# A change to a kernel

A Trainium2 kernel in Tile. Each change is traced through the code before it is run; then its result is given, and at the end why.

## The inputs

From the reference program:

~~~python
kernel_name = 'mk_cond_resid_d1_seqx_r4_d36b50'
def setup_inputs(seed: int=0):
    np.random.seed(seed)
    _w = jnp.asarray
    def _rec_inputs():
        import jax
        import jax.numpy as jnp
        _rk = jax.random.key(seed)
        x = -0.0005207 + 1.001 * jax.random.normal(jax.random.fold_in(_rk, 1), (8, 512, 256), jnp.float32)
        _lenS = 512 - jax.random.randint(jax.random.fold_in(_rk, 7), (8,), 0, max(1, 512 // 4) + 1, jnp.int32)
        _lenS2 = 512 - jax.random.randint(jax.random.fold_in(_rk, 8), (8,), 0, max(1, 512 // 4) + 1, jnp.int32)
        fside_Bx8_0 = jax.random.uniform(jax.random.fold_in(_rk, 11), (8, 8), jnp.float32, 0.0, 0.556406)
        condB_sharedgateprob = jax.random.uniform(jax.random.fold_in(_rk, 12), (8,), jnp.float32, 0.0, 0.794948)
        return (x, fside_Bx8_0, condB_sharedgateprob)
    x, fside_Bx8_0, condB_sharedgateprob = _rec_inputs()
    def _L0_cond_setup():
        import jax, jax.numpy as jnp
        import numpy as np
        E, B, S, D, F = (8, 2, 256, 256, 1024)
        key = jax.random.key(seed)
        ks = jax.random.split(key, 9)
        sc_d = 1.0 / np.sqrt(D)
        sc_f = 1.0 / np.sqrt(F)
        hidden_states = jax.random.normal(ks[0], (B, S, D), dtype=jnp.float32)
        gating_probs = jax.nn.softmax(jax.random.normal(ks[1], (B, E), dtype=jnp.float32), axis=-1)
        shared_gate_prob = jax.nn.sigmoid(jax.random.normal(ks[2], (B, 1), dtype=jnp.float32))
        Wg = jax.random.normal(ks[3], (E, D, F), dtype=jnp.float32) * sc_d
        Wu = jax.random.normal(ks[4], (E, D, F), dtype=jnp.float32) * sc_d
        Wd = jax.random.normal(ks[5], (E, F, D), dtype=jnp.float32) * sc_f
        Sg = jax.random.normal(ks[6], (D, F), dtype=jnp.float32) * sc_d
        Su = jax.random.normal(ks[7], (D, F), dtype=jnp.float32) * sc_d
        Sd = jax.random.normal(ks[8], (F, D), dtype=jnp.float32) * sc_f
        return {'hidden_states': hidden_states, 'gating_probs': gating_probs, 'shared_gate_prob': shared_gate_prob, 'Wg': Wg, 'Wu': Wu, 'Wd': Wd, 'Sg': Sg, 'Su': Su, 'Sd': Sd}
    _L0_cond_all = _L0_cond_setup()
    _L0_cond_in = {k: v for k, v in _L0_cond_all.items() if k in ('Wg', 'Wu', 'Wd', 'Sg', 'Su', 'Sd')}
    del _L0_cond_all
    return {'x': x, 'fside_Bx8_0': fside_Bx8_0, 'condB_sharedgateprob': condB_sharedgateprob, 'L0_cond_Wg': _L0_cond_in['Wg'], 'L0_cond_Wu': _L0_cond_in['Wu'], 'L0_cond_Wd': _L0_cond_in['Wd'], 'L0_cond_Sg': _L0_cond_in['Sg'], 'L0_cond_Su': _L0_cond_in['Su'], 'L0_cond_Sd': _L0_cond_in['Sd']}
~~~

## The kernel

This version passes the check below.

~~~python
from contextlib import ExitStack
from functools import partial
import concourse.bass as bass
import concourse.tile as tile
from concourse import mybir
from concourse.bass import ts
from concourse.masks import make_identity
from concourse._compat import with_exitstack
F32 = mybir.dt.float32
AF = mybir.ActivationFunctionType
ALU = mybir.AluOpType
PSUM = bass.MemoryType.PSUM
@with_exitstack
def kernel_body(
    ctx: ExitStack,
    tc: tile.TileContext,
    x: bass.AP,
    gates: bass.AP,
    shared_gate: bass.AP,
    Wg: bass.AP,
    Wu: bass.AP,
    Wd: bass.AP,
    Sg: bass.AP,
    Su: bass.AP,
    Sd: bass.AP,
    out: bass.AP,
):
    nc = tc.nc
    B, S, D = x.shape
    E, _, F = Wg.shape
    P = 128
    NT = S // P
    NE = E + 1
    NI = 4
    GRP = F // (NI * P)
    NH = B // NI
    CI = (0.0, 1.0, -1.0, 2.0)
    PAIRS = ((1, 0), (0, 2), (3, 0), (1, 2), (3, 1), (3, 2))
    OWN = (0, 1, 2, 3)
    SWAPPED = 5
    const = ctx.enter_context(tc.tile_pool(name="const", bufs=1))
    wpool = ctx.enter_context(tc.tile_pool(name="w", bufs=5))
    atpool = ctx.enter_context(tc.tile_pool(name="at", bufs=3))
    upool = ctx.enter_context(tc.tile_pool(name="u", bufs=3))
    xpool = ctx.enter_context(tc.tile_pool(name="xp", bufs=4))
    vpool = ctx.enter_context(tc.tile_pool(name="v", bufs=3))
    bpool = ctx.enter_context(tc.tile_pool(name="b", bufs=2))
    ppool = ctx.enter_context(tc.tile_pool(name="p", bufs=6))
    ddpool = ctx.enter_context(tc.tile_pool(name="dd", bufs=8))
    hpool = ctx.enter_context(tc.tile_pool(name="h", bufs=11))
    sumpool = ctx.enter_context(tc.tile_pool(name="sum", bufs=8))
    tpool = ctx.enter_context(tc.tile_pool(name="t", bufs=2))
    apool = ctx.enter_context(tc.tile_pool(name="ap", bufs=1))
    zpool = ctx.enter_context(tc.tile_pool(name="z", bufs=6))
    spool = ctx.enter_context(tc.tile_pool(name="s", bufs=4))
    dpool = ctx.enter_context(tc.tile_pool(name="d", bufs=2))
    iopool = ctx.enter_context(tc.tile_pool(name="io", bufs=2))
    dram = ctx.enter_context(
        tc.tile_pool(name="dram", bufs=1, space=bass.MemoryType.DRAM)
    )
    ps_g = ctx.enter_context(tc.tile_pool(name="ps_g", bufs=3, space=PSUM))
    ps_o = ctx.enter_context(tc.tile_pool(name="ps_o", bufs=1, space=PSUM))
    ident = const.tile([P, P], F32, name="ident")
    make_identity(nc, ident)
    gp = nc.gpsimd
    ve = nc.vector
    def weights(e):
        return (Wg[e], Wu[e], Wd[e]) if e < E else (Sg, Su, Sd)
    coef = const.tile([P, NE, B], F32, name="coef")
    gt = const.tile([P, B, E], F32, name="gt")
    sgt = const.tile([P, B], F32, name="sgt")
    def load_gates():
        nc.scalar.dma_start(
            gt.rearrange("p b e -> p (b e)"),
            gates.rearrange("b e -> (b e)").partition_broadcast(P),
        )
        nc.scalar.dma_start(sgt, shared_gate.partition_broadcast(P))
    def make_coef():
        rest = const.tile([P, B], F32, name="rest")
        gp.tensor_scalar(rest, sgt, -1.0, 1.0, ALU.mult, ALU.add)
        for e in range(E):
            gp.tensor_tensor(coef[:, e, :], gt[:, :, e], rest, ALU.mult)
        gp.tensor_copy(coef[:, E, :], sgt)
    def issue_after(later, *first):
        for at in first:
            tc.add_manual_dep(
                later.ins,
                at.ins.name,
                mybir.DependencyInfo(
                    mybir.DependencyClass.NoSync, mybir.DependencyReason.DATA
                ),
                reason="issue order",
            )
    scratch = {}
    backs = {}
    outgoing = []
    carry_on = {}
    xhub = {}
    xdram = {}
    recent = {}
    latest_h = []
    turned = [False, False]
    po_next = [0]
    held = [False, False]
    def new_po(name, turns=False):
        k = po_next[0]
        if held[k]:
            k = 1 - k
        if not turns:
            po_next[0] = 1 - k
        return ps_o.tile([P, S], F32, tag=f"po{k}", name=name), k
    def load_rows(pool, tag, b):
        rows = []
        for c in range(2):
            if pool is not xpool:
                t = pool.tile([P, 2, D], F32, tag=tag, name=f"xin{b}_{c}")
            elif c == 0:
                both = pool.tile([P, NT, D], F32, tag=tag, name=f"xin{b}")
            if pool is xpool:
                t = both[:, 2 * c : 2 * c + 2]
            nc.sync.dma_start(
                t, x[b].rearrange("(p t) d -> p t d", t=NT)[:, 2 * c : 2 * c + 2, :]
            )
            rows.append(t)
        return rows
    def squares(a, b, q):
        return a[b].rearrange("s (k q d) -> q s k d", k=2, d=32)[q]
    def load_turned(to, b):
        at = x[b].rearrange("(c r t) d -> r t c d", r=32, t=NT)
        for k in (1, 0):
            for q in range(4):
                nc.sync.dma_start(
                    to[k][ts(q, 32)].rearrange("r (t c d) -> r t c d", t=NT, d=32),
                    at[:, :, :, ts(4 * k + q, 32)],
                )
    def first_products(u, rows):
        xt = xhub[0, 0] = xpool.tile([P, 2, S], F32, tag="x", name="x0_0")
        banks = []
        for k in range(2):
            pt, n = new_po(f"ptx0_0_{k}")
            turned[n] = True
            banks.append(pt)
        for m in range(2):
            u.bank[0, 0, m] = new_bank(u, m, "c00")
        def half(t, c):
            return t.rearrange("d (l t h) -> d l t h", l=4, h=32)[:, :, 2 * c : 2 * c + 2]
        def bring(c, k):
            at = banks[k].rearrange("d (l t h) -> d t h l", l=4, h=32)
            for t in range(2):
                nc.tensor.transpose(at[:, 2 * c + t], rows[c][:, t, ts(k, P)], ident)
            (nc.scalar.copy if k else ve.tensor_copy)(half(xt[:, k], c), half(banks[k], c))
        def product(c, m):
            nc.tensor.matmul(
                half(u.bank[0, 0, m], c), u.raw[0][:, m, 0], half(xt[:, 0], c),
                start=c == 0, stop=True, skip_group_check=True,
            )
        bring(0, 0)
        bring(0, 1)
        product(0, 0)
        bring(1, 0)
        product(0, 1)
        bring(1, 1)
        product(1, 0)
        product(1, 1)
    def turn_x(h, rows):
        for i in range(1, NI):
            xt = xpool.tile([P, 2, S], F32, tag="x", name=f"x{h}_{i}")
            for n_, k in enumerate((1, 0)):
                pt, n = new_po(f"ptx{h}_{i}_{k}")
                at = pt.rearrange("d (l t h) -> d t h l", l=4, h=32)
                for t in range(NT):
                    nc.tensor.transpose(at[:, t], rows[i][t // 2][:, t % 2, ts(k, P)], ident)
                turned[n] = True
                if k == 1:
                    nc.scalar.copy(xt[:, 1], pt)
                else:
                    made = ve.scalar_tensor_tensor(
                        xt[:, 0], xt[:, 1], -CI[i], pt, ALU.mult, ALU.add
                    )
                    first_order(units[0], made, "x", i)
                if n_ == 1:
                    xhub[h, i] = xt
                yield
    def prepare(h):
        def tile_of(name):
            return iopool.tile([P, 2, S], F32, tag="io", name=f"{name}{h}")
        for i in range(NI):
            to = xdram[h, i] = dram.tile([P, 2, S], F32, tag=f"xd{h}_{i}", name=f"xd{h}_{i}")
            rows = [
                zpool.tile([P, S], F32, tag="z", name=f"xin{i}_{k}_{h}") for k in range(2)
            ]
            load_turned(rows, NI * h + i)
            yield
            yield
            both = tile_of(f"xt{i}_")
            for k in (1, 0):
                ve.transpose(both[:, k], rows[k])
                if k == 0 and CI[i] != 0.0:
                    ve.scalar_tensor_tensor(
                        both[:, 0], both[:, 1], -CI[i], both[:, 0], ALU.mult, ALU.add
                    )
                yield
            yield
            for k in (1, 0):
                nc.sync.dma_start(to[:, k], both[:, k])
            yield
        for p, (i, j) in enumerate(PAIRS):
            d = CI[i] - CI[j]
            to = dram.tile([P, 3, S], F32, tag=f"xs{h}_{p}", name=f"xs{h}_{p}")
            at = {}
            for n in (i, j):
                at[n] = tile_of(f"f{p}_{n}_")
                issue_after(nc.sync.dma_start(at[n], xdram[h, n]), *recent.values())
            yield
            yield
            v, B_i, B_j = at[i][:, 0], at[i][:, 1], at[j][:, 1]
            gp.tensor_tensor(v, v, at[j][:, 0], ALU.subtract)
            if d != 1.0:
                gp.tensor_scalar(v, v, 1.0 / d, 0.0, ALU.mult, ALU.add)
            yield
            gp.tensor_tensor(B_j, v, B_j, ALU.add)
            yield
            gp.tensor_tensor(B_i, v, B_i, ALU.add)
            yield
            yield
            yield
            for k, made in enumerate((v, B_j, B_i)):
                nc.sync.dma_start(to[:, k], made)
            scratch[h, p] = to
            yield
    def load_x(h, i):
        xhub[h, i] = xpool.tile([P, 2, S], F32, tag="x", name=f"x{h}_{i}")
        nc.sync.dma_start(xhub[h, i], xdram[h, i])
    BEHIND = {
        ("b", 3): ("h", 2, 0),
        ("b", 0): ("x", 2), ("v", 1): ("P", 2), ("h", 2): ("P", 3), ("v", 2): ("other", 0, 1),
        ("b", 1): ("add", 0, 0), ("other", 1, 0): ("add", 0, 0), ("h", 3): ("v", 2), ("v", 3): ("X", 0), ("v", 4): ("X", 1), ("v", 5): ("add", 3, 0),
    }
    def first_order(u, made, *what):
        if u.n == 0:
            u.issued[what] = made
            for late, early in BEHIND.items():
                if what in (late, early) and late in u.issued and early in u.issued:
                    issue_after(u.issued[late], u.issued[early])
    def scale_difference(u):
        while u.unscaled:
            v, s = u.unscaled.pop(0)
            nc.scalar.mul(v, v, s)
    def x_difference(u, p):
        i, j = PAIRS[p]
        v = vpool.tile([P, S], F32, tag="v", name=f"v{u.name}_{p}")
        if (u.h, p) not in scratch:
            d = CI[i] - CI[j]
            made = ve.tensor_sub(v, xhub[u.h, i][:, 0], xhub[u.h, j][:, 0])
            first_order(u, made, "v", p)
            if d != 1.0:
                u.unscaled.append((v, 1.0 / d))
                if p < 3:
                    scale_difference(u)
        else:
            recent["v"] = nc.sync.dma_start(v, scratch[u.h, p][:, 0])
        u.V[p] = v
    def x_sums(u, p):
        i, j = PAIRS[p]
        v = u.V[p]
        b = bpool.tile([P, 2, S], F32, tag="b", name=f"b{u.name}_{p}")
        if (u.h, p) not in scratch:
            first_order(u, ve.tensor_add(b[:, 0], v, xhub[u.h, j][:, 1]), "b", p)
            gp.tensor_tensor(b[:, 1], v, xhub[u.h, i][:, 1], ALU.add)
            scratch[u.h, p] = dram.tile(
                [P, 3, S], F32, tag=f"xs{u.h}_{p}", name=f"xs{u.h}_{p}"
            )
            u.store.append((scratch[u.h, p], v, b))
        else:
            recent["b"] = nc.sync.dma_start(b, scratch[u.h, p][:, 1:3])
        u.VB[p] = b
    def store_forms(u):
        for to, v, b in u.store:
            nc.sync.dma_start(to[:, 0], v)
            nc.sync.dma_start(to[:, 1:3], b)
        u.store = []
    def touch_banks():
        banks = [
            pool.tile([P, S], F32, tag=tag, name=f"touch{tag}{k}")
            for pool, tag, n in ((ps_g, "g0", 3), (ps_g, "g1", 3), (ps_o, "po0", 1), (ps_o, "po1", 1))
            for k in range(n)
        ][:-1]
        zero = zpool.tile([P, 2 * S], mybir.dt.bfloat16, tag="z", name="zero")[:, :P]
        ve.memset(zero, 0.0)
        warm = const.tile([P, 1], F32, name="warm")
        nc.scalar.activation(warm, ident[:, 0:1], AF.Silu)
        for bank in banks:
            nc.tensor.matmul(
                bank.rearrange("p (n f) -> p n f", f=P), zero,
                zero.unsqueeze(1).to_broadcast([P, S // P, P]), start=True, stop=True,
            )
    class Unit:
        pass
    units = []
    for h in range(NH):
        for e in range(NE):
            for g in range(GRP):
                u = Unit()
                u.n, u.h, u.e, u.g = len(units), h, e, g
                u.opens = e == 0 and g == 0
                u.closes = e == NE - 1 and g == GRP - 1
                u.name = f"{h}_{e}_{g}"
                u.raw, u.at, u.U, u.W, u.V, u.VB = {}, {}, {}, {}, {}, {}
                u.Ps, u.Ds, u.f, u.bank, u.h_ = {}, {}, {}, {}, {}
                u.sg, u.rows, u.cols, u.X, u.store = {}, {}, {}, {}, []
                u.sums, u.puts, u.unscaled = [], (), []
                u.ad, u.Ud, u.Wd = {}, {}, {}
                u.issued = {}
                units.append(u)
    def load_w(u, i, queue=nc.sync):
        if i not in u.raw:
            u.raw[i] = wpool.tile([P, 2, 2, P], F32, tag="w", name=f"w{u.name}_{i}")
        t = u.raw[i]
        for m in range(2):
            queue.dma_start(
                t[:, m],
                weights(u.e)[m][:, ts(NI * u.g + i, P)].rearrange(
                    "(k p) f -> p k f", p=P
                ),
            )
    def make_at(u, i):
        raw = u.raw[i]
        if CI[i] == 0.0:
            u.at[i] = raw[:, :, 1]
            return
        t = atpool.tile([P, 2, P], F32, tag="at", name=f"at{u.name}_{i}")
        at_of(t, CI[i], raw[:, :, 0], raw[:, :, 1])
        u.at[i] = t
    def at_of(t, c, a, A):
        if c == -1.0:
            gp.tensor_tensor(t, A, a, ALU.subtract)
        else:
            gp.tensor_tensor(t, a, A, ALU.add)
            if c == 2.0:
                gp.tensor_tensor(t, t, a, ALU.add)
    def w_difference(u, p):
        i, j = PAIRS[p]
        U = upool.tile([P, 2, P], F32, tag="u", name=f"u{u.name}_{p}")
        gp.tensor_tensor(U, u.at[i], u.at[j], ALU.subtract)
        u.U[p] = U
    def w_sums(u, p):
        i, j = PAIRS[p]
        d = CI[i] - CI[j]
        W = bpool.tile([P, 2, 2, P], F32, tag="wb", name=f"wb{u.name}_{p}")
        a = [u.raw[k][:, :, 0] for k in (i, j)]
        if d != 1.0:
            for r in range(2):
                nc.scalar.mul(W[:, r], a[r], d)
                a[r] = W[:, r]
        gp.tensor_tensor(W[:, 0], u.U[p], a[0], ALU.subtract)
        gp.tensor_tensor(W[:, 1], a[1], u.U[p], ALU.subtract)
        u.W[p] = W
    def load_d(u):
        t = dpool.tile([P, NI, D], F32, tag="wd", name=f"wd{u.name}")
        r0 = NI * u.g * P
        nc.sync.dma_start(
            t, weights(u.e)[2][r0 : r0 + NI * P].rearrange("(c p) d -> p c d", p=P)
        )
        u.raw_d = t
    def make_ad(u):
        a, A = u.raw_d[:, :, 0:P], u.raw_d[:, :, P : 2 * P]
        t = dpool.tile([P, NI - 1, P], F32, tag="ad", name=f"ad{u.name}")
        for i in range(NI):
            u.ad[i] = A[:, i]
            if CI[i] != 0.0:
                u.ad[i] = t[:, i - 1]
                at_of(u.ad[i], CI[i], a[:, i], A[:, i])
        u.a2 = dpool.tile([P, NI, P], F32, tag="a2", name=f"a2{u.name}", bufs=1)
        gp.tensor_scalar(u.a2, a, 2.0, 0.0, ALU.mult, ALU.add)
    def d_forms(u, p):
        i, j = PAIRS[p]
        lo, hi = min(i, j), max(i, j)
        U = upool.tile([P, P], F32, tag="ud", name=f"ud{u.name}_{p}", bufs=6)
        gp.tensor_tensor(U, u.ad[i], u.ad[j], ALU.subtract)
        W = upool.tile([P, 2, P], F32, tag="wd", name=f"wd{u.name}_{p}", bufs=6)
        at, d = U.unsqueeze(1).to_broadcast([P, 2, P]), CI[i] - CI[j]
        for c, a in ((2.0, u.a2), (1.0, u.raw_d)):
            if d >= c:
                gp.tensor_tensor(W, at, a[:, lo : hi + 1 : hi - lo, 0:P], ALU.subtract)
                at, d = W, d - c
        u.Ud[p] = U
        u.Wd[p] = {lo: W[:, 0], hi: W[:, 1]}
    def new_bank(u, m, name, spare=False):
        if spare and u.n == 0:
            turned[m] = False
            return ps_o.tile([P, S], F32, tag=f"po{m}", name=f"{name}{m}_{u.name}")
        return ps_g.tile([P, S], F32, tag=f"g{m}", name=f"{name}{m}_{u.name}")
    def finish(u, m, i, j, bank):
        if m == 0:
            s = spool.tile([P, S], F32, tag="sg", name=f"sg{i}{j}_{u.name}")
            nc.scalar.activation(s, bank, AF.Silu)
            u.sg[i, j] = s
        else:
            b = NI * u.h + j
            t = hpool.tile([P, S], F32, tag="h", name=f"h{i}{j}_{u.name}")
            made = ve.scalar_tensor_tensor(
                t, u.sg[i, j], coef[:, u.e, b : b + 1], bank, ALU.mult, ALU.mult
            )
            latest_h[:] = u, made
            first_order(u, made, *(("h", i) if i == j else ("h", i, j)))
            u.h_[i, j] = t
    def P_step(u, i, m):
        if (i, i, m) not in u.bank:
            bank = u.bank[i, i, m] = new_bank(u, m, f"c{i}{i}", i == 3)
            nc.tensor.matmul(
                bank, u.raw[i][:, m, 0], xhub[u.h, i][:, 0], start=True, stop=True
            )
        bank = u.bank[i, i, m]
        if i < 3:
            t = ppool.tile([P, S], F32, tag="p", name=f"P{i}{m}_{u.name}")
            nc.scalar.copy(t, bank)
            u.Ps[i, m] = t
        for p, (k, j) in enumerate(PAIRS):
            if max(k, j) == i:
                o = u.Ps[min(k, j), m]
                t = o
                if i < 3:
                    t = zpool.tile([P, S], F32, tag="z", name=f"f{k}{j}{m}_{u.name}")
                made = ve.tensor_sub(t, o, bank) if k == i else ve.tensor_sub(t, bank, o)
                if (i, m) == (3, 0) and u.n:
                    issue_after(made, *units[u.n - 1].puts)
                u.f[p, m] = t
                if (m, j, k) in ((1, 2, 1), (1, 1, 2), (1, 3, 2), (1, 2, 3)):
                    first_order(u, made, "P", i)
    def Q_step(u, i, m):
        bank = u.bank[i, i, m]
        nc.tensor.matmul(
            bank, u.at[i][:, m], xhub[u.h, i][:, 1],
            start=False, stop=True, skip_group_check=True,
        )
        t = ddpool.tile([P, S], F32, tag="dd", name=f"D{i}{m}_{u.name}")
        u.Ds[i, m] = t
        if u.n == 0 and m == 1:
            nc.scalar.copy(t, bank)
        finish(u, m, i, i, bank)
        if u.n or m == 0:
            nc.scalar.copy(t, bank)
    def seed(u, p):
        i, j = PAIRS[p]
        for m in range(2):
            u.bank[j, i, m] = new_bank(u, m, f"c{j}{i}")
            nc.scalar.copy(u.bank[j, i, m], u.f[p, m])
    def R1_step(u, p, m):
        i, j = PAIRS[p]
        bank = u.bank[j, i, m]
        nc.tensor.matmul(
            bank, u.U[p][:, m], u.V[p], start=False, stop=True, skip_group_check=True
        )
        other = new_bank(u, m, f"c{i}{j}")
        u.bank[i, j, m] = other
        made = ve.tensor_sub(other, u.Ds[j, m], bank)
        first_order(u, made, "other", p, m)
        if m == 0:
            issue_after(made, *u.puts)
    def R_step(u, p, m, r):
        i, j = PAIRS[p] if r == 0 else PAIRS[p][::-1]
        bank = u.bank[i, j, m]
        nc.tensor.matmul(
            bank, u.W[p][:, r, m], u.VB[p][:, r],
            start=False, stop=True, skip_group_check=True,
        )
        if r == 1:
            first_order(u, ve.tensor_add(bank, bank, u.Ds[j, m]), "add", p, m)
        finish(u, m, i, j, bank)
    def h_sums(u, p):
        i, j = PAIRS[p]
        if u.n + 1 == len(units):
            return
        u.X[p] = tpool.tile([P, S], F32, tag="t", name=f"X{p}_{u.name}")
        made = (gp if closes(u) and p in (1, 2, 3, 4) else ve).tensor_tensor(
            u.X[p], u.h_[j, i], u.h_[i, j], ALU.subtract
        )
        first_order(u, made, "X", p)
        for k, l in ((i, j), (j, i)):
            for which, n in (("rows", k), ("cols", l)):
                u.sums.append((which, n, (k, l)))
    def add_sum(u):
        which, n, at = u.sums.pop(0)
        sums = getattr(u, which)
        first = n not in sums
        if first:
            sums[n] = sumpool.tile([P, S], F32, tag="sum", name=f"{which}{n}_{u.name}")
        gp.tensor_tensor(sums[n], u.h_[n, n] if first else sums[n], u.h_[at], ALU.add)
    def flush_sums(u, which, n):
        while any(w == which and k == n for w, k, _ in u.sums):
            add_sum(u)
    def closes(u):
        return u.n + (2 if u.h + 1 == NH else 1) == len(units) * (u.h + 1) // NH
    def down(u, acc):
        def tile_of(key):
            acc[key] = apool.tile(
                [P, S], F32, tag=f"acc{key[0]}{key[1]}", name=f"acc{key[0]}{key[1]}_{u.h}"
            )
            return acc[key]
        def put(key, bank, s):
            if key not in acc:
                if s == 1.0:
                    nc.scalar.copy(tile_of(key), bank)
                else:
                    nc.scalar.mul(tile_of(key), bank, s)
            elif s == 1.0:
                return ve.tensor_add(acc[key], bank, acc[key])
            elif s == -1.0:
                return ve.tensor_sub(acc[key], acc[key], bank)
            else:
                return ve.scalar_tensor_tensor(acc[key], bank, s, acc[key], ALU.mult, ALU.add)
        def seeded(key, w, b):
            po, k = new_po(f"{key[0]}{key[1]}_{u.name}")
            full = key in acc and not turned[k]
            turned[k] = False
            if full:
                nc.scalar.copy(po, acc[key])
            nc.tensor.matmul(
                po, w, b, start=not full, stop=True, skip_group_check=full
            )
            return po, full
        def carried(key, w, b):
            po, full = seeded(key, w, b)
            if full:
                nc.scalar.copy(acc[key], po)
            else:
                put(key, po, 1.0)
            return po if full else acc[key]
        def carried_with(key, w, b, half, s):
            po, full = seeded(key, w, b)
            assert full
            ve.scalar_tensor_tensor(
                acc[key], xhub[u.h, key[1]][:, half], s, po, ALU.mult, ALU.add
            )
        def single(key, w, b):
            po, k = new_po(f"{key[0]}{key[1]}_{u.name}")
            turned[k] = False
            nc.tensor.matmul(po, w, b, start=True, stop=True)
            return po, k
        def pair(p):
            i, j = PAIRS[p]
            d = CI[i] - CI[j]
            def first():
                A, k = single(("r", p), u.Wd[p][i], u.h_[i, j])
                put(("B", j), A, 1.0)
                held[k] = True
                return A, k
            def second():
                args = u.Wd[p][j], u.h_[j, i]
                if p in OWN and not closes(u):
                    carried(("S", p), *args)
                    return
                if p in OWN:
                    o, full = seeded(("S", p), *args)
                    if not full:
                        ve.tensor_add(o, o, acc["S", p])
                else:
                    o, _ = single(("s", p), *args)
                put(("B", i), o, -1.0)
                put(("V", p), o, -1.0)
            if closes(u) and p < SWAPPED:
                second()
                yield
                A, k = first()
            else:
                A, k = first()
                yield
                second()
            yield
            nc.tensor.matmul(
                A, u.Ud[p], u.X[p], start=False, stop=True, skip_group_check=True
            )
            if closes(u):
                made = ve.tensor_add(A, A, acc["V", p])
                if latest_h[0] is u:
                    issue_after(made, latest_h[1])
                u.puts = put(("b", i), A, 1.0 / d), put(("b", j), A, -1.0 / d)
            else:
                put(("V", p), A, 1.0)
            held[k] = False
            po_next[0] = 1 - k
            yield
        done = {}
        for what in (0, 1, 2, 3, 4, "p0", "q0", 5, "q1", "p1", "q2", "p2", "q3", "p3"):
            if isinstance(what, int):
                yield from pair(what)
                continue
            i = int(what[1])
            extra = carry_on.get(u.n)
            if extra is not None and extra[0] == what:
                flush_sums(u, "rows" if what[0] == "p" else "cols", i)
                if what[0] == "p":
                    key, w, b = ("b", i), u.raw_d[:, i, 0:P], u.rows[i]
                else:
                    key, w, b = ("B", i), u.ad[i], u.cols[i]
                carried_with(key, w, b, *extra[1:])
            elif what[0] == "p":
                flush_sums(u, "rows", i)
                done[what] = carried(("b", i), u.raw_d[:, i, 0:P], u.rows[i])
            else:
                flush_sums(u, "cols", i)
                po, _ = single(("q", i), u.ad[i], u.cols[i])
                put(("B", i), po, 1.0)
                done[what] = po
            if closes(u) and f"p{i}" in done and f"q{i}" in done:
                if CI[i] != 0.0:
                    put(("B", i), done[f"p{i}"], -CI[i])
                for r in (0, 1):
                    ends[u.h, i, r] = acc["bB"[r], i]
            yield
    BACK = [(0, 1), (0, 0), (2, 1), (2, 0), (1, 1), (1, 0), (3, 1), (3, 0)]
    def turn_back(h, i, r):
        if i not in backs:
            backs[i] = iopool.tile([P, S // 32, 2, 32], F32, tag="io", name=f"to{h}_{i}")
        t = backs[i]
        ve.transpose(t[:, :, r], ends.pop((h, i, r)).rearrange("p (c d) -> p c d", d=32))
        if (i, 1 - r) not in BACK[BACK.index((i, r)):]:
            for q in range(4):
                outgoing.append((squares(out, NI * h + i, q), t[ts(q, 32)]))
    last_rows = {}
    tails = {}
    ended = {}
    end_rows = {}
    def end_step(kind, i):
        b = NI * (NH - 1) + i
        if kind == "turn":
            t = iopool.tile([P, 2, S], F32, tag="io", name=f"end{i}")
            for r in range(2):
                ve.transpose(t[:, r], ends.pop((NH - 1, i, r)))
            ended[i] = t
        elif kind == "store":
            to = end_rows[i] = dram.tile([S, D], F32, tag=f"end{i}", name=f"endrows{i}")
            at = to.rearrange("(c r t) d -> r t c d", r=32, t=NT)
            for r in range(2):
                for q in range(4):
                    outgoing.append((
                        at[:, :, :, ts(4 * r + q, 32)],
                        ended[i][ts(q, 32), r].rearrange("r (t c d) -> r t c d", t=NT, d=32),
                    ))
        elif kind == "x":
            last_rows[i] = load_rows(xpool, "x", b)
        elif kind == "load":
            at = end_rows[i].rearrange("(p t) d -> p t d", t=NT)
            end_rows[i] = []
            for c in range(2):
                t = sumpool.tile([P, 2, D], F32, tag="sum", name=f"endin{i}_{c}")
                nc.sync.dma_start(t, at[:, 2 * c : 2 * c + 2])
                end_rows[i].append(t)
        else:
            for xr, t in zip(last_rows[i], end_rows[i]):
                gp.tensor_tensor(xr, xr, t, ALU.add)
    def tail(u, i, j, c, *only):
        final = j == NI - 1 and c == 1
        for t in only or range(2):
            first = (j, c, t) not in tails
            if first and t and not final:
                first, tails[j, c, t] = False, tails[j, c, 0]
            elif first:
                pool, tag = (ps_g, f"g{c}") if j == 2 or final and t else (ps_o, f"po{c}")
                tails[j, c, t] = pool.tile([P, 2, D], F32, tag=tag, name=f"tail{j}_{c}_{t}")
            nc.tensor.matmul(
                tails[j, c, t][:, t], u.h_[i, j][:, ts(2 * c + t, P)], u.raw_d[:, i],
                start=first, stop=True, skip_group_check=True,
            )
    def store_rows(j, c, *only):
        b = NI * (NH - 1) + j
        xr = last_rows[j][c]
        for t in only or (slice(0, 2),):
            ve.tensor_add(xr[:, t], tails[j, c, only[0] if only else 0][:, t], xr[:, t])
            at = out[b].rearrange("(p c t) d -> p c t d", c=2, t=2)[:, c]
            nc.sync.dma_start(at[:, t], xr[:, t])
    def hub_steps(u):
        steps = "Q00 Q01 P10 P11 P20 P21 Q10 Q11 Q20 Q21 P30 P31 R00 "
        last = "R01 Q30 S10 Q31" if u.n == 0 else "Q30 R01 Q31"
        for what in (steps + last).split():
            yield what[0], int(what[1]), int(what[2])
    def gate_up(u, nxt):
        def differences(p):
            x_difference(u, p)
            w_difference(u, p)
        def sums(p):
            x_sums(u, p)
            w_sums(u, p)
        for p, make in ((0, w_difference), (0, w_sums), (1, w_difference), (1, w_sums)):
            if u.n != 1 or (p, make) != (1, w_sums):
                make(u, p)
        if u.n == 1:
            for _ in range(2):
                add_sum(units[0])
        if u.n:
            make_at(u, 3)
        if u.n != 1:
            w_difference(u, 2)
        ahead = ((0, x_difference), (0, x_sums), (1, x_difference), (1, x_sums), (2, x_difference))
        if u.n:
            for p, make in ahead:
                make(u, p)
        step = 0
        for kind, i, m in hub_steps(u):
            if (kind, i, m) == ("P", 3, 0) and u.n or (kind, i, m) == ("Q", 1, 0) and u.n == 0:
                seed(u, 0)
            if (kind, i, m) == ("P", 3, 0) and u.n == 0:
                seed(u, 1)
            if kind == "Q":
                Q_step(u, i, m)
                if u.n == 0 and (i, m) == (3, 1):
                    for p, make in ahead[3:]:
                        make(u, p)
            elif kind == "P":
                P_step(u, i, m)
                if u.n == 0 and m == 1 and i in (1, 3):
                    for p, make in ahead[:2] if i == 1 else ahead[2:3]:
                        make(u, p)
            else:
                R1_step(u, 0 if kind == "R" else 1, m)
            step += 1
            if u.n == 1 and step == 4:
                w_difference(u, 2)
                w_sums(u, 1)
            at = range(10, 16) if u.n in LATE_FORMS else range(3, 14, 2)
            if step == at[0] - 1 and u.n and nxt is not None:
                make_ad(u)
            if step in at and u.n and nxt is not None:
                d_forms(u, at.index(step))
            yield
        if u.n == 0:
            make_ad(u)
            for p in range(2):
                d_forms(u, p)
        for p in range(len(PAIRS)):
            last = p + 1 == len(PAIRS)
            if p + 3 < len(PAIRS):
                (differences if u.n else partial(w_difference, u))(p + 3)
            if nxt is not None:
                if p >= 2:
                    load_w(nxt, p - 2)
                    if p < 5:
                        make_at(nxt, p - 2)
            store_forms(u)
            if p == 5 and nxt is not None:
                load_d(nxt)
            if not last and u.n:
                seed(u, p + 1)
            for m in range(2):
                if not last and (u.n or p or m):
                    R1_step(u, p + 1, m)
                elif last and nxt is not None:
                    P_step(nxt, 0, m)
                if u.n or p or m:
                    yield
                for r in range(2):
                    R_step(u, p, m, r)
                    if m == 1 and r == 1:
                        h_sums(u, p)
                        if u.n == 0 and p + 2 < len(PAIRS):
                            seed(u, p + 2)
                        if p + 2 < len(PAIRS):
                            sums(p + 2)
                        if u.n == 0 and p + 2 < len(PAIRS):
                            d_forms(u, p + 2)
                        if u.n == 0 and p < 2:
                            x_difference(u, p + 3)
                    if u.n == 0 and (p, m, r) == (3, 0, 1):
                        x_difference(u, 5)
                    if (p, m, r) in ((1, 0, 0), (3, 1, 0)):
                        scale_difference(u)
                    yield
    HUB = "GGD" * 8
    BLOCK = "GGDGGDGGD"
    CROWDED = "GGD" * 6 + "GDGGGD"
    ORDER = HUB + BLOCK * 6
    OPENING = CROWDED + BLOCK * 6
    FIRST = "TGGTGGTGG" + "G" * 16 + BLOCK * 5
    LAST = CROWDED + BLOCK + "GGXGGXGGX" * 5 + "X" * 19
    TAILS = [
        tuple(int(n) for n in what)
        for what in (
            "000 100 001 101 200 201 300 301 110 111 010 011 210 211 310 311 "
            "220 020 120 221 021 121 330 030 130 331 320 321 031 230 1310 2310 1311 2311"
        ).split()
    ]
    END_STEPS = {
        7: (("turn", 0), ("store", 0)), 16: (("turn", 1), ("store", 1)), 18: (("x", 0),),
        20: (("turn", 2), ("store", 2), ("x", 1)), 22: (("load", 0), ("x", 2)),
        24: (("turn", 3), ("store", 3), ("x", 3)), 28: (("add", 0),), 30: (("load", 1),),
        34: (("add", 1),), 37: (("load", 2),), 40: (("add", 2),), 44: (("load", 3),),
        47: (("add", 3),),
    }
    for i in range(NI):
        c = CI[i]
        for what, half, s in (("p", 0, 1.0), ("q", 1, 1.0 + c * c), ("p", 1, c), ("q", 0, c)):
            if s != 0.0:
                carry_on[3 + len(carry_on)] = f"{what}{i}", half, s
    TAKE = 22
    LATE_FORMS = (1, len(units) // NH, len(units) // NH + 1)
    ends = {}
    since_close = 1000
    AHEAD_AT = (8, 11, 14, 17, 20)
    BACK_AT = (6,10,11,13,15,18,20,23)
    HAND = {mybir.EngineType.PE, mybir.EngineType.Pool}
    by_hand = ExitStack()
    by_hand.enter_context(tc.manual_schedule(engines=HAND))
    first_by_hand = ExitStack()
    first_by_hand.enter_context(
        tc.manual_schedule(engines={mybir.EngineType.Activation})
    )
    load_w(units[0], 0, nc.scalar)
    load_gates()
    touch_banks()
    loaded = []
    for i in range(NI):
        loaded.append(load_rows(hpool, "h", i))
        if i:
            load_w(units[0], i)
    turning = turn_x(0, loaded)
    first_products(units[0], loaded[0])
    for m in range(2):
        P_step(units[0], 0, m)
    load_d(units[0])
    make_coef()
    for i in range(NI):
        make_at(units[0], i)
    behind, acc, ahead = iter(()), {}, prepare(1)
    for u in units:
        final = u.closes
        if u.opens and u.h:
            since_close = 0
        nxt = units[u.n + 1] if u.n + 1 < len(units) else None
        g = gate_up(u, nxt)
        nG = nD = 0
        for what in FIRST if u.n == 0 else LAST if nxt is None else OPENING if u.opens else ORDER:
            if what == "G":
                if nG == TAKE:
                    for _ in behind:
                        pass
                    if u.opens:
                        acc = {}
                    behind = down(u, acc) if nxt is not None else iter(())
                if final and nxt is not None and nG in (18, 21, 24, 27):
                    load_x(u.h + 1, (nG - 18) // 3)
                if nxt is None:
                    for what_, i in END_STEPS.get(nG, ()):
                        end_step(what_, i)
                if outgoing:
                    nc.sync.dma_start(*outgoing.pop(0))
                if nG > TAKE and nG % 2 == 0 and u.sums:
                    add_sum(u)
                for _ in range(2 if u.n in LATE_FORMS else 1):
                    if nG < TAKE and u.n and units[u.n - 1].sums:
                        add_sum(units[u.n - 1])
                next(g)
                nG += 1
            elif what == "T":
                for _ in range(2):
                    next(turning, None)
            elif what == "X":
                i, *at = TAILS.pop(0)
                tail(u, i, *at)
                if all(list(other[1:])[: len(at)] != at for other in TAILS):
                    store_rows(*at)
            else:
                next(behind, None)
                since_close += 1
                nD += 1
                if u.n >= 2 and nD in AHEAD_AT:
                    next(ahead, None)
                if u.opens and since_close in BACK_AT:
                    turn_back(u.h - 1, *BACK[BACK_AT.index(since_close)])
        for _ in g:
            pass
        if u.closes:
            for _ in ahead:
                pass
        if u.n == 0:
            first_by_hand.close()
        for _ in turning:
            pass
    by_hand.close()
_INS = [
    "x",
    "fside_Bx8_0",
    "condB_sharedgateprob",
    "L0_cond_Wg",
    "L0_cond_Wu",
    "L0_cond_Wd",
    "L0_cond_Sg",
    "L0_cond_Su",
    "L0_cond_Sd",
]
_OUTS = [((8, 512, 256), "float32")]
def kernel(**inputs):
    import numpy as _np
    import concourse.bacc as _bacc
    import concourse.tile as _tile
    from concourse import mybir as _mybir
    from concourse.bass_utils import run_bass_kernel_spmd as _run
    nc = _bacc.Bacc("TRN2", target_bir_lowering=False, num_devices=1)
    arrays, args = {}, []
    for name in _INS:
        a = _np.ascontiguousarray(inputs[name])
        arrays[f"in_{name}_dram"] = a
        args.append(nc.dram_tensor(f"in_{name}_dram", a.shape, _mybir.dt.from_np(a.dtype), kind="ExternalInput").ap())
    for i, (shape, dtype) in enumerate(_OUTS):
        dt = _mybir.dt.from_np(_np.dtype(dtype))
        args.append(nc.dram_tensor(f"out_{i}_dram", shape, dt, kind="ExternalOutput").ap())
    with _tile.TileContext(nc) as tc:
        kernel_body(tc, *args)
    r = _run(nc, [arrays], core_ids=[0])
    got = tuple(r.results[0][f"out_{i}_dram"] for i in range(len(_OUTS)))
    return got[0]
~~~

## The check

Each version is built for the chip and then run in the instruction-level simulator with its race detector on. The run must end, and the outputs must be finite and agree with the reference within bounds. A version can fail by a data race, a semaphore race, a deadlock, NaN or inf, wrong values, a read of memory that it has not written, or a refusal by the build. The simulator fills memory that was never written with NaN and refuses most reads of bytes that still belong to an earlier tile. Tile gives a tile its slot at its first write; tiles of one tag take their slots in the order in which the code first writes them, while other ready work may be reordered; a deadlock over slots is found when the kernel is built.

## Change 1, to the kernel above

~~~diff
--- before.py
+++ after.py
@@ -47,11 +47,11 @@
     bpool = ctx.enter_context(tc.tile_pool(name="b", bufs=2))
     ppool = ctx.enter_context(tc.tile_pool(name="p", bufs=6))
     ddpool = ctx.enter_context(tc.tile_pool(name="dd", bufs=8))
-    hpool = ctx.enter_context(tc.tile_pool(name="h", bufs=11))
-    sumpool = ctx.enter_context(tc.tile_pool(name="sum", bufs=8))
+    hpool = ctx.enter_context(tc.tile_pool(name="h", bufs=4))
+    sumpool = ctx.enter_context(tc.tile_pool(name="sum", bufs=1))
     tpool = ctx.enter_context(tc.tile_pool(name="t", bufs=2))
     apool = ctx.enter_context(tc.tile_pool(name="ap", bufs=1))
-    zpool = ctx.enter_context(tc.tile_pool(name="z", bufs=6))
+    zpool = ctx.enter_context(tc.tile_pool(name="z", bufs=5))
     spool = ctx.enter_context(tc.tile_pool(name="s", bufs=4))
     dpool = ctx.enter_context(tc.tile_pool(name="d", bufs=2))
     iopool = ctx.enter_context(tc.tile_pool(name="io", bufs=2))
@@ -61,6 +61,7 @@
     ps_g = ctx.enter_context(tc.tile_pool(name="ps_g", bufs=3, space=PSUM))
     ps_o = ctx.enter_context(tc.tile_pool(name="ps_o", bufs=1, space=PSUM))
     ident = const.tile([P, P], F32, name="ident")
+    sums = sumpool.tile([P, 8, S], F32, name="sums")
     make_identity(nc, ident)
     gp = nc.gpsimd
     ve = nc.vector
@@ -112,7 +113,9 @@
     def load_rows(pool, tag, b):
         rows = []
         for c in range(2):
-            if pool is not xpool:
+            if pool is sums:
+                t = sums[:, 2 * b + c].rearrange("p (t d) -> p t d", d=D)
+            elif pool is not xpool:
                 t = pool.tile([P, 2, D], F32, tag=tag, name=f"xin{b}_{c}")
             elif c == 0:
                 both = pool.tile([P, NT, D], F32, tag=tag, name=f"xin{b}")
@@ -308,8 +311,8 @@
                 u.raw, u.at, u.U, u.W, u.V, u.VB = {}, {}, {}, {}, {}, {}
                 u.Ps, u.Ds, u.f, u.bank, u.h_ = {}, {}, {}, {}, {}
                 u.sg, u.rows, u.cols, u.X, u.store = {}, {}, {}, {}, []
-                u.sums, u.puts, u.unscaled = [], (), []
-                u.ad, u.Ud, u.Wd = {}, {}, {}
+                u.sums, u.puts, u.unscaled, u.summed = [], (), [], set()
+                u.ad, u.Ud, u.Wd, u.hp = {}, {}, {}, {}
                 u.issued = {}
                 units.append(u)
     def load_w(u, i, queue=nc.sync):
@@ -397,7 +400,13 @@
             u.sg[i, j] = s
         else:
             b = NI * u.h + j
-            t = hpool.tile([P, S], F32, tag="h", name=f"h{i}{j}_{u.name}")
+            if i == j:
+                t = hpool.tile([P, S], F32, tag="h", name=f"h{i}{j}_{u.name}")
+            else:
+                lo, hi = min(i, j), max(i, j)
+                if (lo, hi) not in u.hp:
+                    u.hp[lo, hi] = hpool.tile([P, 2, S], F32, tag="hp", name=f"hp{lo}{hi}_{u.name}", bufs=4)
+                t = u.hp[lo, hi][:, int(i > j)]
             made = ve.scalar_tensor_tensor(
                 t, u.sg[i, j], coef[:, u.e, b : b + 1], bank, ALU.mult, ALU.mult
             )
@@ -476,18 +485,41 @@
             u.X[p], u.h_[j, i], u.h_[i, j], ALU.subtract
         )
         first_order(u, made, "X", p)
+        left = []
         for k, l in ((i, j), (j, i)):
             for which, n in (("rows", k), ("cols", l)):
-                u.sums.append((which, n, (k, l)))
+                if (which, n) not in u.summed:
+                    u.summed.add((which, n))
+                    u.sums.append((((which, n),), (k, l)))
+                else:
+                    left.append((which, n))
+        if left:
+            u.sums.append((tuple(left), (min(i, j), max(i, j))))
+    def slot(which, n):
+        return n if which == "rows" else 7 - n
     def add_sum(u):
-        which, n, at = u.sums.pop(0)
-        sums = getattr(u, which)
-        first = n not in sums
-        if first:
-            sums[n] = sumpool.tile([P, S], F32, tag="sum", name=f"{which}{n}_{u.name}")
-        gp.tensor_tensor(sums[n], u.h_[n, n] if first else sums[n], u.h_[at], ALU.add)
+        if not u.sums:
+            return
+        what, at = u.sums.pop(0)
+        if len(what) == 1:
+            (which, n), = what
+            getattr(u, which)[n] = sums[:, slot(which, n)]
+            gp.tensor_tensor(sums[:, slot(which, n)], u.h_[n, n], u.h_[at], ALU.add)
+            return
+        lo, hi = at
+        pair = u.hp[at]
+        if len(what) == 4:
+            gp.dma_start(
+                sums[:, lo : hi + 1 : hi - lo], pair, accum_op=ALU.add
+            )
+            gp.dma_start(
+                sums[:, 7 - hi : 7 - lo + 1 : hi - lo], pair, accum_op=ALU.add
+            )
+        else:
+            assert {n for _, n in what} == {lo}
+            gp.dma_start(sums[:, lo : 7 - lo + 1 : 7 - 2 * lo], pair, accum_op=ALU.add)
     def flush_sums(u, which, n):
-        while any(w == which and k == n for w, k, _ in u.sums):
+        while any((which, n) in what for what, _ in u.sums):
             add_sum(u)
     def closes(u):
         return u.n + (2 if u.h + 1 == NH else 1) == len(units) * (u.h + 1) // NH
@@ -643,7 +675,7 @@
             at = end_rows[i].rearrange("(p t) d -> p t d", t=NT)
             end_rows[i] = []
             for c in range(2):
-                t = sumpool.tile([P, 2, D], F32, tag="sum", name=f"endin{i}_{c}")
+                t = sums[:, 2 * i + c].rearrange("p (t d) -> p t d", d=D)
                 nc.sync.dma_start(t, at[:, 2 * c : 2 * c + 2])
                 end_rows[i].append(t)
         else:
@@ -809,7 +841,7 @@
     touch_banks()
     loaded = []
     for i in range(NI):
-        loaded.append(load_rows(hpool, "h", i))
+        loaded.append(load_rows(sums, "h", i))
         if i:
             load_w(units[0], i)
     turning = turn_x(0, loaded)
~~~

### Trace

1. Diff, in order.
 - Pools: `h` goes from 11 to 4 slots, `sum` from 8 to 1, `z` from 6 to 5.
 - New tile `sums` [128, 8, 512] F32.
 - `load_rows` may use `sums[:, 2*b+c]` as its rows.
 - `Unit` gains `summed` and `hp`.
 - `finish`: off-diagonal h tiles become halves of a pair tile, tag `hp`, 4 slots.
 - `h_sums`/`add_sum`/`flush_sums`: first additions stay on Pool; the rest become `gp.dma_start(..., accum_op=ALU.add)` into strided slots of `sums`.
 - `end_step` "load" targets `sums`; the opening loads go there too.

2. Space per partition. Before: 22 + 16 + 12 = 50 KiB. After: h 4×2 = 8, hp 4×4 = 16, sums 8×2 = 16, z 5×2 = 10, again 50 KiB. Nothing grows.

3. Names. `gate_up` defines its own `def sums(p)`. Does it hide the tile? It is local to `gate_up`; `add_sum`, `load_rows` and `end_step` see the outer tile, and `add_sum` no longer assigns a local `sums`. `(which, n), = what` unpacks a one-element tuple. `u.hp[at]` uses keys (lo, hi), and `at` is built with min and max. Unit 1 calls `add_sum(units[0])` twice; `if not u.sums: return` covers an empty list.

4. Arithmetic of the slots. `int(i > j)` puts h[lo,hi] in half 0 and h[hi,lo] in half 1.
 - Rows: slots lo, hi receive halves 0, 1: rows[lo] += h[lo,hi], rows[hi] += h[hi,lo]. Correct.
 - Cols: slots 7-hi, 7-lo receive halves 0, 1: cols[hi] += h[lo,hi], cols[lo] += h[hi,lo]. Correct.
 - Two-entry case: slots lo and 7-lo, i.e. rows[lo] and cols[lo]. Correct.
 By pair: p0 (1,0) gives four singles. p1 (0,2) gives singles cols2, rows2 and leaves rows0, cols0. p2 (3,0) gives rows3, cols3 and leaves rows0, cols0. p3 to p5 leave four. The assert `{lo}` holds with lo = 0; slice 0:8:7 selects 0 and 7. Thirteen entries; every slot is written by a single before any accumulate.

5. Legality. An accumulating DMA must be issued from GpSimd, which the Trainium skill's page on DMA states; `gp` is that. Both sides are F32 in SBUF, 128 partitions in dim 0, later steps inside the row (7×512 + 512 = 4096 elements). No destination element is named twice in one DMA.

6. Can two accumulates lose an update? The same page warns that an accumulate reads its destination and writes later, so the earlier semaphore must be awaited. Rows1 is hit by p3 and then p4. Both write rows1's slot of one Tile tile, a tracked WAW (as is the Pool single before them), and Tile generates the semaphore waits. Issue order on one queue would not suffice; the tracked dependency is what closes it. Its exact wait instruction is not printed, so a small doubt remains.

7. Reuse of `sums` between units. At nG == 22, `for _ in behind: pass` emits all of down(u-1) before `add_sum(u)`, which first runs at nG 24. In unit 0 the rows are read by `first_products` and by six `turning` steps in the three T's, all before nG 24. In the last unit ("load", 0) is at nG 22, after the draining loop. The remaining hazards are WAR on one tile, tracked.

8. Slots of `h`. Unit u+1 writes h00 at its nG 0. Diagonals of u are read only by singles: p0's at 24, 26, 28, 30; p1's (pushed at 27) at 32, 34; p2's (pushed at 33) at 38, 40. All are emitted earlier. Four slots suffice.

9. Slots of `hp`, ordinary unit. Pair p is first written at nG 20 + 6p.
 - Pair 4 (44) reuses pair 0: down reads it by nG 27, singles by 30.
 - Pair 5 (50) reuses pair 1: down by 33, DMA at 36.
 - Next unit's pairs 0 to 3 (20, 26, 32, 38) reuse pairs 2 to 5. Pair 5's DMA is popped at the next unit's nG 0; its matmuls come in that hub. All precede.

10. `hp`, last unit. Pair 4's h31 is written in block 4's fifth G; pair 0's last reader, tail "011", is index 11, the X after that block's sixth G. A reader after the writer: a cycle? PE order is R(4,1,0), R(4,1,1), tail 011. Neither matmul reads h31; both banks exist already. Tail 011 needs po1, freed by `store_rows(0,1)`, which needs the Pool add at nG 28. Vector is not in `HAND`, so h31 can be delayed past other ready work. The bank for c32 (m = 1) waits on h31, but its PE user comes in block 5, after tail 011. Pair 5 needs pair 1, last read by "021" at index 20; its own first reader is "320", index 26. Tails 16 to 21 take g0/g1 slots freed by c13, whose h13 write follows tail 011. No cycle.

11. Slots of `z`. A unit writes f00, f01, f10, f30, f11, f31: six into five. f31 needs f00 freed by seed(0), which the code issues later. PE's Q21 waits on f31's read of bank c22. Does seed(0) need Q21? It needs f00, f01 and the slot of c00, freed after Q00/Q01. From unit 1 on, Activation is free to run it early. In unit 0 Activation is in hand order, but seed(0) precedes Q10 and the copies ahead of it do not read f31.

12. `z` together with `prepare`. Each i takes six calls, five calls per unit. Rows of i = 3 are loaded in unit 5 (call 19) and transposed at calls 21 and 22, in unit 6 after its hub. So unit 6 starts with three free slots; seed(0) returns two; f31 needs one more, and seed(1) comes too late. Is that a deadlock? `ve.transpose(both[:, k], rows[k])` needs only the loaded rows and an `io` slot; xt1's is long free. Vector is scheduled automatically, so the transposes are ready work and can go ahead of f31. Unit 5 holds only one row. Closed, though by reordering rather than by code order.

13. Weighing. Arithmetic, space and first writes agree. The riskiest accesses are the repeated accumulates, closed by tracked writes to one tile, and the z slots in unit 6, closed by the independent `ve.transpose`. A deadlock found by the build is the likeliest failure if one occurs; the forecast is that the version passes.

Verdict before the run: it passes the check (chance of passing: 75 in 100).

### Result

The version passed the check. It also gave the right result on a Trainium2 chip.

## Why change 1 passed

A near version deadlocked:

~~~text
DeadlockException: Deadlock detected!
Tile wd0_1_0_1108 (needed by I-1109, InstDMACopy from kernel.py::364) is waiting for a slot of tag 'wd' of pool 'd' (bufs=2); all of that tag's slots are held by wd0_0_0_193, wd0_0_1_656.
Tile h33_0_0_0_365 (needed by I-366, InstTensorScalarPtr from kernel.py::410) is waiting for a slot of tag 'h' of pool 'h' (bufs=3); all of that tag's slots are held by h00_0_0_0_246, h11_0_0_0_320, h22_0_0_0_330.
Tile S0_0_0_0_455 (needed by I-456, InstMatmult from kernel.py::550) is waiting for a slot of tag 'po1' of pool 'ps_o' (bufs=1); all of that tag's slots are held by c331_0_0_0_341.
[cut]
~~~

From that version to this one:

~~~diff
--- before.py
+++ after.py
@@ -48,9 +48,9 @@
     ppool = ctx.enter_context(tc.tile_pool(name="p", bufs=6))
     ddpool = ctx.enter_context(tc.tile_pool(name="dd", bufs=8))
-    hpool = ctx.enter_context(tc.tile_pool(name="h", bufs=3))
+    hpool = ctx.enter_context(tc.tile_pool(name="h", bufs=4))
     sumpool = ctx.enter_context(tc.tile_pool(name="sum", bufs=1))
     tpool = ctx.enter_context(tc.tile_pool(name="t", bufs=2))
     apool = ctx.enter_context(tc.tile_pool(name="ap", bufs=1))
-    zpool = ctx.enter_context(tc.tile_pool(name="z", bufs=6))
+    zpool = ctx.enter_context(tc.tile_pool(name="z", bufs=5))
     spool = ctx.enter_context(tc.tile_pool(name="s", bufs=4))
     dpool = ctx.enter_context(tc.tile_pool(name="d", bufs=2))
~~~

Each unit writes four diagonal h tiles, and `hpool` now gives them exactly four slots. All four are written in the hub, before any `add_sum` of that unit, so with one slot fewer h33 must wait for a release that the code issues later.

The near version's message shows this. With `bufs=3`, h33 waits on h00, h11 and h22, while S0 waits on po1, held by c331, the bank that h33's instruction reads. The release rule is in the code. h00's last read is the third addition of pair 0, at nG 28, and h11's the fourth, at nG 30.

S0 is issued on PE after nG 25. `R_step(1, 1, *)`, at nG 26 and 27, stands behind it. At nG 27 `sums(3)` puts Pool work that reuses pair 1's `b` slot and `wb` slot ahead of the nG 28 addition, and pair 1's slots need those R steps. That link is likely, since the message is cut and does not name it.

With four slots h33 is written at once, c331 is read, and po1 goes to S0. The near diff also takes `z` from 6 to 5; no printed wait names `z`, and five slots built.

The accumulates into `sums` hold because Tile orders overlapping writes to one tile.

The trace in hindsight. Step 8 reached the deciding count, "Four slots suffice", but argued only reuse by the next unit. It did not note that h33 is written before any diagonal is released, nor the po1 wait that makes three slots fatal.

One false number in step 8: "Unit u+1 writes h00 at its nG 0". At nG 0 Q00 writes the Silu tile and D00 but no h tile; h00 comes with Q01, at nG 1. The conclusion stands.

The counts in steps 2, 4, 9, 10 and 12 recount correctly.

Step 6 left the exact wait between accumulates as a doubt; the simulator's race detector found none, and the chip gave the right result. Step 12 relied on reordering of the transposes; the build accepted five `z` slots.

To carry over. When a change splits a tag and cuts its slots, count the tiles of that tag first written before the first release, and check whether the waiting write also holds a PSUM bank that an engine scheduled by hand needs before that release.
